# A change to a kernel

A Trainium2 kernel in Tile for eight cores. Each change is traced through the code before it is run; then its result is given, and at the end why.

## The kernel

This version passes the check below.

~~~python
import ml_dtypes
import numpy as np
from collections import deque
from contextlib import ExitStack
from concourse import bass, mybir
from concourse.libnrt import PhysicalAddress, logical_to_physical_core_id
from concourse.kernels.custom_comms.operand import get_peer_info
F32 = mybir.dt.float32
BF = mybir.dt.bfloat16
ALU = mybir.AluOpType
ACTF = mybir.ActivationFunctionType
AX = mybir.AxisListType
ET = mybir.EngineType
P = 128
SHIFT = 30.0
GROUPS = [list(range(8))]
def input_shard_spec():
    return {
        "x": (("core_a", "core_b"), "hbm", None),
        "ctx_768": (("core_a", "core_b"), "hbm", None),
    }
def _rope_tables():
    inv_freq = 1.0 / 10000.0 ** (np.arange(0, 32, 2, dtype=np.float32) / 32)
    t = np.arange(1024, dtype=np.float32)
    fr = np.einsum("i,j->ij", t, inv_freq).astype(np.float32)
    c, s = np.cos(fr), np.sin(fr)
    return np.ascontiguousarray(np.concatenate([c, c, -s, s], axis=-1).astype(ml_dtypes.bfloat16))
def _peer(arm, rank):
    base = arm.logical - arm.logical % 8
    phys = logical_to_physical_core_id(base + rank, arm.node_id_4)
    return get_peer_info(arm.pa, PhysicalAddress.from_phys(phys, node_id=arm.node_id_4))
def kernel(tc, ins, outs):
    nc = tc.nc
    out = outs[0]
    pid = nc.sync.partition_id()
    half = pid % 2
    x_d = ins["x"].rearrange("a t d -> (a t) d")
    ctx_d = ins["ctx_768"].rearrange("a t d -> (a t) d")
    rope = nc.inline_tensor(_rope_tables(), name="rope_tab")
    ident_d = nc.inline_tensor(np.eye(128).astype(ml_dtypes.bfloat16), name="ident_tab")
    with ExitStack() as es:
        sb = es.enter_context(tc.tile_pool(name="sb", bufs=1))
        wk2 = es.enter_context(tc.tile_pool(name="wk2", bufs=2))
        pP = es.enter_context(tc.tile_pool(name="pP", bufs=6))
        psS = es.enter_context(tc.psum_pool(name="psS", bufs=3))
        psA = es.enter_context(tc.psum_pool(name="psA", bufs=2))
        mhalf = sb.tile([P, 16], F32, name="mhalf")
        nc.gpsimd.memset(mhalf[:], -0.5)
        ident = sb.tile([P, P], BF, name="ident")
        gam = sb.tile([P, 4], F32, name="gam")
        bet = sb.tile([P, 4], F32, name="bet")
        nw = sb.tile([P, 4], F32, name="nw")
        bo = sb.tile([P, 512], BF, name="bo")
        x_sb = sb.tile([P, 4, 512], BF, name="x_sb")
        ctx_sb = sb.tile([P, 4, 384], BF, name="ctx_sb")
        wk_sb = sb.tile([P, 3, 1024], BF, name="wk_sb")
        wq_sb = sb.tile([P, 4, 1024], BF, name="wq_sb", tag="wq")
        wv_sb = sb.tile([P, 3, 1024], BF, name="wv_sb")
        wo_sb = sb.tile([P, 8, 512], BF, name="wo_sb")
        w1q_sb = sb.tile([P, 4, 512], BF, name="w1q_sb")
        w1kv_sb = sb.tile([P, 3, 1024], BF, name="w1kv_sb")
        w1o_sb = sb.tile([P, 4, 512], BF, name="w1o_sb")
        rtab = sb.tile([P, 4, 4, 16], BF, name="rtab")
        x_r = x_d[:, :].rearrange("(n p) d -> p n d", p=P)
        ctx_r = ctx_d[:, :].rearrange("(n p) d -> p n d", p=P)
        wk_r = ins["L0_xattn_Wk"].rearrange("(k p) n -> p k n", p=P)
        wq_r = ins["L0_xattn_Wq"].rearrange("(k p) n -> p k n", p=P)
        wv_r = ins["L0_xattn_Wv"].rearrange("(k p) n -> p k n", p=P)
        nc.sync.dma_start(x_sb[:, 0:2, :], x_r[:, 0:2, :])
        nc.scalar.dma_start(ident[:], ident_d[:, :])
        nc.scalar.dma_start(ctx_sb[:], ctx_r)
        with nc.allow_non_contiguous_dma(reason="small"):
            nc.gpsimd.dma_start(gam[:], ins["L0_xattn_gamma"].rearrange("(k p) -> p k", p=P))
            nc.gpsimd.dma_start(bet[:], ins["L0_xattn_beta"].rearrange("(k p) -> p k", p=P))
            nc.gpsimd.dma_start(nw[:], ins["L1_xattn_norm_w"].rearrange("(k p) -> p k", p=P))
        nc.sync.dma_start(wk_sb[:, :, 0:256], wk_r[:, :, 0:256])
        nc.scalar.dma_start(wq_sb[:, :, 0:256], wq_r[:, :, 0:256])
        nc.sync.dma_start(wv_sb[:, :, 0:512], wv_r[:, :, 0:512])
        nc.sync.dma_start(wk_sb[:, :, 256:1024], wk_r[:, :, 256:1024])
        nc.sync.dma_start(wq_sb[:, :, 256:1024], wq_r[:, :, 256:1024])
        nc.sync.dma_start(x_sb[:, 2:4, :], x_r[:, 2:4, :])
        nc.sync.dma_start(wv_sb[:, :, 512:1024], wv_r[:, :, 512:1024])
        nc.sync.dma_start(bo[:], ins["L0_xattn_bo"].rearrange("(o n) -> o n", o=1).broadcast_to([P, 512]))
        nc.sync.dma_start(rtab[:].rearrange("p n a b -> p n (a b)"),
                          rope[bass.ds(half * 512, 512), :].rearrange("(n p) c -> p n c", p=P))
        nc.sync.dma_start(w1kv_sb[:], ins["L1_xattn_wkv"].rearrange("(k p) n -> p k n", p=P))
        nc.sync.dma_start(wo_sb[:], ins["L0_xattn_Wo"].rearrange("(k p) n -> p k n", p=P))
        nc.sync.dma_start(w1q_sb[:], ins["L1_xattn_wq"].rearrange("(k p) n -> p k n", p=P))
        nc.sync.dma_start(w1o_sb[:], ins["L1_xattn_wout"].rearrange("(k p) n -> p k n", p=P))
        KN, VN = 4 * 512, 4 * 8 * 65
        ctxT = sb.tile([P, 3, 512], BF, name="ctxT")
        hT = sb.tile([P, 4, 512], BF, name="hT", tag="hT")
        KVo = [sb.tile([P, KN + VN], BF, name=f"KVo{g}") for g in range(2)]
        KVr = [sb.tile([P, KN + VN], BF, name=f"KVr{g}") for g in range(2)]
        QT = sb.tile([P, 8, 512], BF, name="QT")
        part = sb.tile([P, 8, 260], F32, name="part", tag="part")
        O = sb.tile([P, 4, 1024], BF, name="O", tag="O")
        OT = sb.tile([P, 8, 512], BF, name="OT", tag="OT")
        x1 = sb.tile([P, 4, 512], F32, name="x1")
        K1N, V1N = 4 * 512, 4 * 16 * 33
        KV1o = sb.tile([P, K1N + V1N], BF, name="KV1o")
        KV1r = sb.tile([P, K1N + V1N], BF, name="KV1r")
        Q1z = sb.tile([P, 4, 4, 2, 128], BF, name="Q1z")
        q1t = sb.tile([P, 4, 2, 512], BF, name="q1t")
        k1n = sb.tile([P, 4, 512], BF, name="k1n")
        D0 = sb.tile([P, 16, 4], F32, name="D0")
        D1 = sb.tile([P, 4, 16], F32, name="D1")
        def kt_ap(t, g, p4):
            return t[g][:, p4 * 512:(p4 + 1) * 512]
        def v_ap(t, g):
            return t[g][:, KN:KN + VN].rearrange("p (k h d) -> p k h d", k=4, d=65)
        def v1_ap(t):
            return t[:, K1N:K1N + V1N].rearrange("p (k h d) -> p k h d", k=4, d=33)
        for g in range(2):
            nc.vector.memset(v_ap(KVo, g)[:, :, :, 64:65], 1.0)
        nc.vector.memset(v1_ap(KV1o)[:, :, :, 32:33], 1.0)
        def ring(name, shape, dt):
            return psS.tile(shape, dt, name=name, tag="S")
        def ecopy(eng, dst, src):
            if eng == "a":
                nc.scalar.copy(dst, src)
            else:
                nc.vector.tensor_copy(dst, src)
        st = sb.tile([P, 4, 6], F32, name="st")
        mv = sb.tile([P, 4, 2], F32, name="mv")
        rstd = sb.tile([P, 4], F32, name="rstd")
        xh = sb.tile([P, 4, 512], BF, name="xh", tag="xh")
        def layernorm(b):
            for n in (2 * b, 2 * b + 1):
                nc.vector.bn_stats(st[:, n, :], x_sb[:, n, :])
                nc.vector.bn_aggr(mv[:, n, :], st[:, n, :])
            sl = slice(2 * b, 2 * b + 2)
            nc.vector.tensor_scalar(rstd[:, sl], mv[:, sl, 1], 1e-5, None, ALU.add)
            nc.gpsimd.tensor_tensor(rstd[:, sl], rstd[:, sl], mhalf[:, 0:2], ALU.pow)
            for n in (2 * b, 2 * b + 1):
                nc.vector.tensor_scalar(xh[:, n, :], x_sb[:, n, :], mv[:, n, 0:1], rstd[:, n:n + 1],
                                        ALU.subtract, ALU.mult)
        layernorm(0)
        def t_ctx():
            ps = ring("tp", [P, 2048], BF)
            for k in range(3):
                for n in range(4):
                    nc.tensor.transpose(ps[:, (k * 4 + n) * P:(k * 4 + n + 1) * P],
                                        ctx_sb[:, n, k * P:(k + 1) * P], ident[:])
            nc.scalar.copy(ctxT[:].rearrange("p k c -> p (k c)"), ps[:, 0:1536])
        def t_h(b, acts):
            ps = ring("tp", [P, 1024], BF)
            for k in range(4):
                for n in range(2):
                    nc.tensor.transpose(ps[:, (k * 2 + n) * P:(k * 2 + n + 1) * P],
                                        xh[:, 2 * b + n, k * P:(k + 1) * P], ident[:])
            for k in range(4):
                o, i = hT[:, k, b * 256:(b + 1) * 256], ps[:, k * 256:(k + 1) * 256]
                if k in acts:
                    nc.scalar.activation(o, i, ACTF.Identity, bias=bet[:, k:k + 1], scale=gam[:, k:k + 1])
                else:
                    nc.vector.tensor_scalar(o, i, gam[:, k:k + 1], bet[:, k:k + 1], ALU.mult, ALU.add)
        def q_proj(b, p0, np_, e):
            ps = ring("qp", [P, 4, 256], F32)
            for i in range(np_):
                p = p0 + i
                for k in range(4):
                    nc.tensor.matmul(ps[:, i, :], lhsT=wq_sb[:, k, p * P:(p + 1) * P],
                                     rhs=hT[:, k, b * 256:(b + 1) * 256], start=(k == 0), stop=(k == 3))
            ecopy(e, QT[:, p0:p0 + np_, b * 256:(b + 1) * 256], ps[:, 0:np_, :])
        def k_proj(p0, e):
            ps = ring("kp", [P, 2, 512], F32)
            for i in range(2):
                p = p0 + i
                for k in range(3):
                    nc.tensor.matmul(ps[:, i, :], lhsT=wk_sb[:, k, p * P:(p + 1) * P],
                                     rhs=ctxT[:, k, :], start=(k == 0), stop=(k == 2))
            o = (p0 % 4) * 512
            ecopy(e, KVo[p0 // 4][:, o:o + 1024], ps[:].rearrange("p a c -> p (a c)"))
        def v_proj(kt0, g, e):
            ps = ring("vp", [P, 2, 512], F32)
            for i in range(2):
                kt = kt0 + i
                for k in range(3):
                    nc.tensor.matmul(ps[:, i, :], lhsT=ctxT[:, k, kt * P:(kt + 1) * P],
                                     rhs=wv_sb[:, k, g * 512:(g + 1) * 512], start=(k == 0), stop=(k == 2))
            ecopy(e, v_ap(KVo, g)[:, kt0:kt0 + 2, :, 0:64], ps[:].rearrange("p a (h d) -> p a h d", d=64))
        def ot_tr(b):
            ps = ring("otp", [P, 8, 256], BF)
            for p in range(8):
                for n in range(2):
                    nc.tensor.transpose(ps[:, p, n * P:(n + 1) * P], O[:, 2 * b + n, p * P:(p + 1) * P], ident[:])
            nc.vector.tensor_copy(OT[:, :, b * 256:(b + 1) * 256], ps[:])
        rst = sb.tile([P, 4, 6], F32, name="rst")
        rmv = sb.tile([P, 4, 2], F32, name="rmv")
        rr = sb.tile([P, 4], F32, name="rr")
        xn = sb.tile([P, 4, 512], BF, name="xn", tag="xh")
        xnT = sb.tile([P, 4, 512], BF, name="xnT", tag="hT")
        def wo_proj(q):
            ps = ring("wo", [P, 512], F32)
            for p in range(8):
                nc.tensor.matmul(ps[:], lhsT=OT[:, p, q * P:(q + 1) * P], rhs=wo_sb[:, p, :],
                                 start=(p == 0), stop=(p == 7))
            nc.vector.scalar_tensor_tensor(x1[:, q, :], ps[:], 0.125, x1[:, q, :], ALU.mult, ALU.add)
            nc.vector.bn_stats(rst[:, q, :], x1[:, q, :])
            nc.vector.bn_aggr(rmv[:, q, :], rst[:, q, :])
            nc.vector.scalar_tensor_tensor(rr[:, q:q + 1], rmv[:, q, 0:1], rmv[:, q, 0:1], rmv[:, q, 1:2],
                                           ALU.mult, ALU.add)
            nc.vector.tensor_scalar(rr[:, q:q + 1], rr[:, q:q + 1], 1e-5, None, ALU.add)
            nc.gpsimd.tensor_tensor(rr[:, q:q + 1], rr[:, q:q + 1], mhalf[:, 0:1], ALU.pow)
            nc.vector.tensor_scalar(xn[:, q, :], x1[:, q, :], rr[:, q:q + 1], None, ALU.mult)
        def xn_tr(b):
            ps = ring("tp", [P, 1024], BF)
            for k in range(4):
                for n in range(2):
                    nc.tensor.transpose(ps[:, (k * 2 + n) * P:(k * 2 + n + 1) * P],
                                        xn[:, 2 * b + n, k * P:(k + 1) * P], ident[:])
            nc.vector.tensor_copy(xnT[:, :, b * 256:(b + 1) * 256], ps[:].rearrange("p (k c) -> p k c", k=4))
        def rope_norm(raw, tab, writes, qscale):
            t1 = wk2.tile([P, 512], BF, name="t1", tag="t1")
            t2 = wk2.tile([P, 512], BF, name="t2", tag="t2")
            ss = wk2.tile([P, 16], F32, name="ss", tag="ss")
            rn = wk2.tile([P, 16], F32, name="rn", tag="rn")
            rnb = wk2.tile([P, 16], BF, name="rnb", tag="rnb")
            r4 = raw[:].rearrange("p (h a d) -> p h a d", a=2, d=16)
            o4 = t2[:].rearrange("p (h a d) -> p h a d", a=2, d=16)
            cosb = tab[:, 0:2, :].rearrange("p a d -> p (a d)").unsqueeze(1).broadcast_to([P, 16, 32])
            nsb = tab[:, 2, :].unsqueeze(1).broadcast_to([P, 16, 16])
            psb = tab[:, 3, :].unsqueeze(1).broadcast_to([P, 16, 16])
            nc.vector.tensor_tensor(t1[:].rearrange("p (h d) -> p h d", d=32),
                                    raw[:].rearrange("p (h d) -> p h d", d=32), cosb, ALU.mult)
            nc.vector.tensor_tensor(o4[:, :, 0, :], r4[:, :, 1, :], nsb, ALU.mult)
            nc.vector.tensor_tensor(o4[:, :, 1, :], r4[:, :, 0, :], psb, ALU.mult)
            nc.vector.tensor_tensor(t1[:], t1[:], t2[:], ALU.add)
            nc.vector.tensor_tensor(t2[:], t1[:], t1[:], ALU.mult)
            nc.vector.tensor_reduce(ss[:], t2[:].rearrange("p (h d) -> p h d", d=32), AX.X, ALU.add)
            nc.vector.tensor_scalar(ss[:], ss[:], 1e-24, qscale, ALU.max, ALU.mult)
            nc.gpsimd.tensor_tensor(rn[:], ss[:], mhalf[:], ALU.pow)
            nc.vector.tensor_copy(rnb[:], rn[:])
            writes(t1, rnb)
        def kv1_proj(kt, e):
            ps = ring("k1p", [P, 2, 512], F32)
            for i in range(2):
                for k in range(3):
                    nc.tensor.matmul(ps[:, i, :], lhsT=ctxT[:, k, kt * P:(kt + 1) * P],
                                     rhs=w1kv_sb[:, k, i * 512:(i + 1) * 512], start=(k == 0), stop=(k == 2))
            def wr(t1, rnb):
                nc.vector.tensor_tensor(k1n[:, kt, :].rearrange("p (h d) -> p h d", d=32),
                                        t1[:].rearrange("p (h d) -> p h d", d=32),
                                        rnb[:].unsqueeze(2).broadcast_to([P, 16, 32]), ALU.mult)
            kv = wk2.tile([P, 512], BF, name="raw", tag="raw")
            nc.vector.tensor_copy(kv[:], ps[:, 0, :])
            ecopy(e, v1_ap(KV1o)[:, kt, :, 0:32], ps[:, 1, :].rearrange("p (h d) -> p h d", d=32))
            rope_norm(kv, rtab[:, kt], wr, 1.0)
        def k1_tr():
            ps = ring("k1t", [P, 2048], BF)
            for t in range(4):
                for j in range(4):
                    nc.tensor.transpose(ps[:, (t * 4 + j) * P:(t * 4 + j + 1) * P],
                                        k1n[:, j, t * P:(t + 1) * P], ident[:])
            nc.vector.tensor_copy(KV1o[:, 0:K1N], ps[:])
        def q1_proj(q):
            ps = ring("q1p", [P, 512], F32)
            for k in range(4):
                nc.tensor.matmul(ps[:], lhsT=xnT[:, k, q * P:(q + 1) * P], rhs=w1q_sb[:, k, :],
                                 start=(k == 0), stop=(k == 3))
            def wr(t1, rnb):
                for par in range(2):
                    nc.vector.tensor_tensor(
                        q1t[:, q, par, :].rearrange("p (h a d) -> p h a d", a=2, d=32)[:, :, par, :],
                        t1[:].rearrange("p (h a d) -> p h a d", a=2, d=32)[:, :, par, :],
                        rnb[:].rearrange("p (h a) -> p h a", a=2)[:, :, par].unsqueeze(2).broadcast_to([P, 8, 32]),
                        ALU.mult)
            raw = wk2.tile([P, 512], BF, name="raw", tag="raw")
            nc.vector.tensor_copy(raw[:], ps[:])
            rope_norm(raw, rtab[:, q], wr, 1.0 / 32.0)
        def q1_tr(q):
            ps = ring("q1tp", [P, 1024], BF)
            for i in range(8):
                t, par = i // 2, i % 2
                nc.tensor.transpose(ps[:, i * P:(i + 1) * P], q1t[:, q, par, t * P:(t + 1) * P], ident[:])
            nc.vector.tensor_copy(Q1z[:, q].rearrange("p t a c -> p (t a c)"), ps[:])
        O1 = sb.tile([P, 4, 512], BF, name="O1", tag="xh")
        O1T = sb.tile([P, 4, 512], BF, name="O1T", tag="hT")
        yb = sb.tile([P, 4, 512], BF, name="yb")
        evs = {}
        def o1_tr(q):
            ps = ring("o1t", [P, 512], BF)
            for k in range(4):
                nc.tensor.transpose(ps[:, k * P:(k + 1) * P], O1[:, q, k * P:(k + 1) * P], ident[:])
            nc.vector.tensor_copy(O1T[:, :, q * P:(q + 1) * P], ps[:].rearrange("p (k c) -> p k c", k=4))
        def w1o_proj(q):
            ps = ring("w1o", [P, 512], F32)
            for k in range(4):
                nc.tensor.matmul(ps[:], lhsT=O1T[:, k, q * P:(q + 1) * P], rhs=w1o_sb[:, k, :],
                                 start=(k == 0), stop=(k == 3))
            nc.vector.tensor_tensor(yb[:, q, :], ps[:], x1[:, q, :], ALU.add)
        o5 = out.rearrange("b (h n p) d -> (b h) n p d", h=2, p=P)
        def send_out(q):
            ev = sb.tile([P, 8, 512], BF, name=f"ev{q}", tag=("wq", "part", "OT", "O")[q])
            with tc.collective(replica_groups=GROUPS, shared_outs=[ev[:]], sems=1, stream=f"out{q}") as cc:
                inc = cc.remote_dma_broadcast_einops(ev[:], yb[:, q, :], remote_sem=cc.sems[0],
                                                     repeat="R p f -> S p R f")
                cc.wait_inc(cc.sems[0], inc, acquire=[ev[:]])
            nc.sync.dma_start(o5[:, q, :, :].rearrange("r p d -> p r d"), ev[:])
        def pair_send(pieces, name):
            with tc.collective(replica_groups=GROUPS, shared_outs=[d[:] for d, _ in pieces],
                               sems=len(pieces), stream=name) as cc:
                for arm in tc.SwitchCoreId([ET.Pool], n=128):
                    pr = _peer(arm, (arm.logical % 8) ^ 1)
                    for (d, s), sem in zip(pieces, cc.sems):
                        cc.remote_dma(d[:], s[:], remote_sem=sem, pid=pr.peer_pid, routing_id=pr.peer_routing_id,
                                      dma_engine_mask=pr.peer_dma_mask)
                        cc.wait_inc(sem, bin(pr.peer_dma_mask).count("1"), acquire=[d[:]])
        chunks = []
        for p in range(8):
            for kp in range(2):
                chunks.append(("A", 0, p, kp))
        for p in range(8):
            for kp in range(2, 4):
                chunks.append(("B", 0, p, kp))
        for p in range(8):
            for kp in range(4):
                chunks.append(("C", 1, p, kp))
        for q in range(4):
            for tp in range(2):
                for kt in range(8):
                    chunks.append(("D", q, tp, kt))
        n = len(chunks)
        st_S, st_P, acc = {}, {}, {}
        def src0(kt):
            return (KVo, kt) if kt < 4 else (KVr, kt - 4)
        def S(i):
            kind, b, u, kk = chunks[i]
            s = psS.tile([P, 2, 512], F32, name="S", tag="S")
            if kind != "D":
                for j in range(2):
                    T, kt = src0(2 * kk + j)
                    for h in range(2):
                        r = slice(64 * h, 64 * h + 64)
                        nc.tensor.matmul(s[:, h, j * 256:(j + 1) * 256],
                                         lhsT=kt_ap(T, u // 4, u % 4)[r, kt * P:(kt + 1) * P],
                                         rhs=QT[r, u, b * 256:(b + 1) * 256], start=True, stop=True,
                                         skip_group_check=True)
            else:
                T, kt = (KV1o, kk) if kk < 4 else (KV1r, kk - 4)
                for h in range(2):
                    r = slice(64 * h, 64 * h + 64)
                    for tt in range(2):
                        c = (2 * u + tt) * 512 + kt * P
                        nc.tensor.matmul(s[:, h, tt * 256:(tt + 1) * 256], lhsT=T[r, c:c + P],
                                         rhs=Q1z[r, b, 2 * u + tt].rearrange("p a c -> p (a c)"),
                                         start=True, stop=True, skip_group_check=True)
            st_S[i] = s
        def E(i):
            kind = chunks[i][0]
            pt = pP.tile([P, 2, 512], BF, name="Pt", tag="Pt")
            nc.scalar.activation(pt[:], st_S.pop(i)[:], ACTF.Exp, bias=(0.0 if kind == "D" else -SHIFT))
            st_P[i] = pt
        def A(i):
            kind, b, u, kk = chunks[i]
            pt = st_P.pop(i)
            if kind != "D":
                first, last = kk == (2 if kind == "B" else 0), kk == (1 if kind == "A" else 3)
                if first:
                    acc[0] = psA.tile([P, 512], F32, name="acc", tag="acc")
                a = acc[0]
                for j in range(2):
                    T, kt = src0(2 * kk + j)
                    for h in range(2):
                        for q in range(2):
                            o = (h * 2 + q) * 65
                            nc.tensor.matmul(a[:, o:o + 65],
                                             lhsT=pt[:, h, j * 256 + q * P:j * 256 + (q + 1) * P],
                                             rhs=v_ap(T, u // 4)[:, kt, 2 * (u % 4) + h, :],
                                             start=(first and j == 0 and h == 0 and q == 0),
                                             stop=(last and j == 1), skip_group_check=True)
                if last:
                    if kind == "A":
                        nc.vector.tensor_copy(part[:, u, :], a[:, 0:260])
                        return
                    tot = wk2.tile([P, 260], F32, name="tot", tag="tot")
                    if kind == "B":
                        nc.vector.tensor_tensor(tot[:], a[:, 0:260], part[:, u, :], ALU.add)
                    else:
                        nc.vector.tensor_copy(tot[:], a[:, 0:260])
                    tv = tot[:].rearrange("p (h q d) -> p h q d", h=2, d=65)
                    dsl = D0[:, 2 * u:2 * u + 2, 2 * b:2 * b + 2]
                    rc = wk2.tile([P, 2, 2], F32, name="rc", tag="rc")
                    nc.vector.tensor_copy(dsl, tv[:, :, :, 64])
                    nc.vector.reciprocal(rc[:], dsl)
                    nc.vector.tensor_tensor(
                        O[:, 2 * b:2 * b + 2, u * P:(u + 1) * P].rearrange("p q (h d) -> p h q d", h=2),
                        tv[:, :, :, 0:64], rc[:].unsqueeze(3).broadcast_to([P, 2, 2, 64]), ALU.mult)
            else:
                if kk == 0:
                    acc[0] = psA.tile([P, 512], F32, name="acc", tag="acc")
                a = acc[0]
                T, kt = (KV1o, kk) if kk < 4 else (KV1r, kk - 4)
                for i in range(8):
                    tt, h, par = i // 4, (i // 2) % 2, i % 2
                    c = tt * 256 + par * P
                    nc.tensor.matmul(a[:, i * 33:(i + 1) * 33], lhsT=pt[:, h, c:c + P],
                                     rhs=v1_ap(T)[:, kt, 8 * u + i, :],
                                     start=(kk == 0 and i == 0), stop=(kk == 7), skip_group_check=True)
                if kk == 7:
                    tot = wk2.tile([P, 264], F32, name="tot1", tag="tot1")
                    nc.vector.tensor_copy(tot[:], a[:, 0:264])
                    tv = tot[:].rearrange("p (h d) -> p h d", d=33)
                    dsl = D1[:, b, 8 * u:8 * u + 8]
                    rc = wk2.tile([P, 8], F32, name="rc1", tag="rc1")
                    nc.vector.tensor_copy(dsl, tv[:, :, 32])
                    nc.vector.reciprocal(rc[:], dsl)
                    nc.vector.tensor_tensor(
                        O1[:, b, u * 256:(u + 1) * 256].rearrange("p (h d) -> p h d", d=32),
                        tv[:, :, 0:32], rc[:].unsqueeze(2).broadcast_to([P, 8, 32]), ALU.mult)
        man = tc.manual_schedule(engines={ET.PE, ET.Activation})
        man.__enter__()
        def late_prep():
            nc.gpsimd.memset(q1t[:], 0.0)
            for n in range(4):
                nc.gpsimd.tensor_tensor(x1[:, n, :], x_sb[:, n, :], bo[:], ALU.add)
            for k in range(4):
                nc.gpsimd.tensor_scalar(w1q_sb[:, k, :], w1q_sb[:, k, :], nw[:, k:k + 1], 0.0, ALU.mult, ALU.add)
        t_ctx()
        k_proj(0, "a")
        t_h(0, (1, 3))
        q_proj(0, 0, 2, "v")
        tasks = deque()
        def add(d, fn, *a):
            tasks.append((d, lambda: fn(*a)))
        add(-1, v_proj, 0, 0, "v")
        add(-1, v_proj, 2, 0, "a")
        add(-1, k_proj, 2, "v")
        add(0, q_proj, 0, 2, 2, "a")
        add(0, lambda: layernorm(1))
        add(1, k_proj, 4, "v")
        add(1, late_prep)
        add(2, q_proj, 0, 4, 4, "a")
        add(2, v_proj, 0, 1, "v")
        add(3, v_proj, 2, 1, "a")
        add(3, k_proj, 6, "v")
        add(4.5, lambda: pair_send([(KVr[g], KVo[g]) for g in range(2)], "kv0"))
        add(6, t_h, 1, ())
        add(7, q_proj, 1, 0, 4, "a")
        add(8, q_proj, 1, 4, 4, "v")
        for kt in range(4):
            add(10 + 2 * kt, kv1_proj, kt, "v")
        add(18, k1_tr)
        add(18.6, lambda: pair_send([(KV1r, KV1o)], "kv1"))
        add(18, ot_tr, 0)
        add(20, wo_proj, 0)
        add(22, wo_proj, 1)
        add(24, xn_tr, 0)
        add(25, q1_proj, 0)
        add(26, q1_proj, 1)
        add(28, q1_tr, 0)
        add(29, q1_tr, 1)
        add(34, ot_tr, 1)
        add(35, wo_proj, 2)
        add(37, wo_proj, 3)
        add(39, xn_tr, 1)
        add(40, q1_proj, 2)
        add(41, q1_proj, 3)
        add(43, q1_tr, 2)
        add(44, q1_tr, 3)
        for q in range(3):
            add(42 + 8 * q, o1_tr, q)
            add(43 + 8 * q, w1o_proj, q)
            add(43 + 8 * q, send_out, q)
        for j in (0, 1):
            S(j)
            E(j)
        while tasks[0][0] < 0:
            tasks.popleft()[1]()
        nper = n // 2
        for m in range(nper):
            for j in (2 * m + 2, 2 * m + 3):
                if j < n:
                    S(j)
                    E(j)
            for j in (2 * m, 2 * m + 1):
                A(j)
            while tasks and tasks[0][0] <= m:
                tasks.popleft()[1]()
        while tasks:
            tasks.popleft()[1]()
        o1_tr(3)
        w1o_proj(3)
        send_out(3)
        man.__exit__(None, None, None)
~~~

## The check

Each version is built for the chip and then run in the instruction-level simulator with its race detector on. The run must end, and the outputs must be finite and agree with the reference within bounds. A version can fail by a data race, a semaphore race, a deadlock, NaN or inf, wrong values, a read of memory that it has not written, or a refusal by the build. The simulator fills memory that was never written with NaN and refuses most reads of bytes that still belong to an earlier tile. Tile gives a tile its slot at its first write; tiles of one tag take their slots in the order in which the code first writes them, while other ready work may be reordered; a deadlock over slots is found when the kernel is built. The race detector takes semaphore waits and drains, with what follows from them, as order. Queue order serves between TensorE's matmuls and transposes, except in the row-tile case below; on another engine it does not order a compute instruction's write after an earlier compute instruction's read, whatever the distance. It also counts as data races, when nothing orders them, two engines on one PSUM bank and 32-partition quadrant, reads included; two matmuls from different row tiles of one tiling mode into one bank and quadrant; and two Pool instructions in which different Q7 cores both read or both write the same 16 partitions, the cores being counted from each operand's start partition. A wait on an engine's compute instruction covers its earlier compute instructions. Most reads of SBUF or PSUM bytes last written under another tensor's name are refused, padding included.

## Change 1, to the kernel above

~~~diff
--- before.py
+++ after.py
@@ -47,8 +47,8 @@
         mhalf = sb.tile([P, 16], F32, name="mhalf")
         nc.gpsimd.memset(mhalf[:], -0.5)
         ident = sb.tile([P, P], BF, name="ident")
-        gam = sb.tile([P, 4], F32, name="gam")
-        bet = sb.tile([P, 4], F32, name="bet")
+        gb = sb.tile([P, 8], F32, name="gb")
+        gam, bet = gb[:, 0:4], gb[:, 4:8]
         nw = sb.tile([P, 4], F32, name="nw")
         bo = sb.tile([P, 512], BF, name="bo")
         x_sb = sb.tile([P, 4, 512], BF, name="x_sb")
@@ -66,13 +66,13 @@
         wk_r = ins["L0_xattn_Wk"].rearrange("(k p) n -> p k n", p=P)
         wq_r = ins["L0_xattn_Wq"].rearrange("(k p) n -> p k n", p=P)
         wv_r = ins["L0_xattn_Wv"].rearrange("(k p) n -> p k n", p=P)
+        small = sb.tile([P, 12], BF, name="small")
         nc.sync.dma_start(x_sb[:, 0:2, :], x_r[:, 0:2, :])
         nc.scalar.dma_start(ident[:], ident_d[:, :])
         nc.scalar.dma_start(ctx_sb[:], ctx_r)
         with nc.allow_non_contiguous_dma(reason="small"):
-            nc.gpsimd.dma_start(gam[:], ins["L0_xattn_gamma"].rearrange("(k p) -> p k", p=P))
-            nc.gpsimd.dma_start(bet[:], ins["L0_xattn_beta"].rearrange("(k p) -> p k", p=P))
-            nc.gpsimd.dma_start(nw[:], ins["L1_xattn_norm_w"].rearrange("(k p) -> p k", p=P))
+            nc.sync.dma_start(small[:, 0:4], ins["L0_xattn_gamma"].rearrange("(k p) -> p k", p=P))
+            nc.sync.dma_start(small[:, 4:8], ins["L0_xattn_beta"].rearrange("(k p) -> p k", p=P))
         nc.sync.dma_start(wk_sb[:, :, 0:256], wk_r[:, :, 0:256])
         nc.scalar.dma_start(wq_sb[:, :, 0:256], wq_r[:, :, 0:256])
         nc.sync.dma_start(wv_sb[:, :, 0:512], wv_r[:, :, 0:512])
@@ -80,6 +80,8 @@
         nc.sync.dma_start(wq_sb[:, :, 256:1024], wq_r[:, :, 256:1024])
         nc.sync.dma_start(x_sb[:, 2:4, :], x_r[:, 2:4, :])
         nc.sync.dma_start(wv_sb[:, :, 512:1024], wv_r[:, :, 512:1024])
+        with nc.allow_non_contiguous_dma(reason="small"):
+            nc.sync.dma_start(small[:, 8:12], ins["L1_xattn_norm_w"].rearrange("(k p) -> p k", p=P))
         nc.sync.dma_start(bo[:], ins["L0_xattn_bo"].rearrange("(o n) -> o n", o=1).broadcast_to([P, 512]))
         nc.sync.dma_start(rtab[:].rearrange("p n a b -> p n (a b)"),
                           rope[bass.ds(half * 512, 512), :].rearrange("(n p) c -> p n c", p=P))
@@ -135,7 +137,10 @@
             for n in (2 * b, 2 * b + 1):
                 nc.vector.tensor_scalar(xh[:, n, :], x_sb[:, n, :], mv[:, n, 0:1], rstd[:, n:n + 1],
                                         ALU.subtract, ALU.mult)
+        man = tc.manual_schedule(engines={ET.PE, ET.Activation, ET.DVE, ET.Pool})
+        man.__enter__()
         layernorm(0)
+        nc.gpsimd.tensor_copy(gb[:], small[:, 0:8])
         def t_ctx():
             ps = ring("tp", [P, 2048], BF)
             for k in range(3):
@@ -211,11 +216,13 @@
                     nc.tensor.transpose(ps[:, (k * 2 + n) * P:(k * 2 + n + 1) * P],
                                         xn[:, 2 * b + n, k * P:(k + 1) * P], ident[:])
             nc.vector.tensor_copy(xnT[:, :, b * 256:(b + 1) * 256], ps[:].rearrange("p (k c) -> p k c", k=4))
+        later = deque()
+        def rope_fin():
+            later.popleft()()
         def rope_norm(raw, tab, writes, qscale):
             t1 = wk2.tile([P, 512], BF, name="t1", tag="t1")
             t2 = wk2.tile([P, 512], BF, name="t2", tag="t2")
             ss = wk2.tile([P, 16], F32, name="ss", tag="ss")
-            rn = wk2.tile([P, 16], F32, name="rn", tag="rn")
             rnb = wk2.tile([P, 16], BF, name="rnb", tag="rnb")
             r4 = raw[:].rearrange("p (h a d) -> p h a d", a=2, d=16)
             o4 = t2[:].rearrange("p (h a d) -> p h a d", a=2, d=16)
@@ -230,9 +237,8 @@
             nc.vector.tensor_tensor(t2[:], t1[:], t1[:], ALU.mult)
             nc.vector.tensor_reduce(ss[:], t2[:].rearrange("p (h d) -> p h d", d=32), AX.X, ALU.add)
             nc.vector.tensor_scalar(ss[:], ss[:], 1e-24, qscale, ALU.max, ALU.mult)
-            nc.gpsimd.tensor_tensor(rn[:], ss[:], mhalf[:], ALU.pow)
-            nc.vector.tensor_copy(rnb[:], rn[:])
-            writes(t1, rnb)
+            nc.gpsimd.tensor_tensor(rnb[:], ss[:], mhalf[:], ALU.pow)
+            later.append(lambda: writes(t1, rnb))
         def kv1_proj(kt, e):
             ps = ring("k1p", [P, 2, 512], F32)
             for i in range(2):
@@ -409,9 +415,8 @@
                     nc.vector.tensor_tensor(
                         O1[:, b, u * 256:(u + 1) * 256].rearrange("p (h d) -> p h d", d=32),
                         tv[:, :, 0:32], rc[:].unsqueeze(2).broadcast_to([P, 8, 32]), ALU.mult)
-        man = tc.manual_schedule(engines={ET.PE, ET.Activation})
-        man.__enter__()
         def late_prep():
+            nc.gpsimd.tensor_copy(nw[:], small[:, 8:12])
             nc.gpsimd.memset(q1t[:], 0.0)
             for n in range(4):
                 nc.gpsimd.tensor_tensor(x1[:, n, :], x_sb[:, n, :], bo[:], ALU.add)
@@ -441,28 +446,34 @@
         add(8, q_proj, 1, 4, 4, "v")
         for kt in range(4):
             add(10 + 2 * kt, kv1_proj, kt, "v")
-        add(18, k1_tr)
-        add(18.6, lambda: pair_send([(KV1r, KV1o)], "kv1"))
+            add(13 + 2 * kt, rope_fin)
         add(18, ot_tr, 0)
+        add(21, k1_tr)
+        add(21.6, lambda: pair_send([(KV1r, KV1o)], "kv1"))
         add(20, wo_proj, 0)
         add(22, wo_proj, 1)
         add(24, xn_tr, 0)
         add(25, q1_proj, 0)
         add(26, q1_proj, 1)
-        add(28, q1_tr, 0)
-        add(29, q1_tr, 1)
+        add(28, rope_fin)
+        add(29, rope_fin)
+        add(30, q1_tr, 0)
+        add(31, q1_tr, 1)
         add(34, ot_tr, 1)
         add(35, wo_proj, 2)
         add(37, wo_proj, 3)
         add(39, xn_tr, 1)
         add(40, q1_proj, 2)
         add(41, q1_proj, 3)
-        add(43, q1_tr, 2)
-        add(44, q1_tr, 3)
+        add(43, rope_fin)
+        add(44, rope_fin)
+        add(45, q1_tr, 2)
+        add(46, q1_tr, 3)
         for q in range(3):
             add(42 + 8 * q, o1_tr, q)
             add(43 + 8 * q, w1o_proj, q)
             add(43 + 8 * q, send_out, q)
+        tasks = deque(sorted(tasks, key=lambda t: t[0]))
         for j in (0, 1):
             S(j)
             E(j)
~~~

### Trace

1. The hunks in order.
 - `gam` and `bet` become slices of a new F32 tile `gb` [P, 8].
 - A BF tile `small` [P, 12] is added. Gamma and beta load into columns 0:8 on the sync queue.
 - The norm weight loads into columns 8:12, later on the same queue.
 - `manual_schedule` opens before `layernorm(0)` and its engine set grows from PE and Activation to PE, Activation, DVE and Pool. A Pool copy `small[:, 0:8]` to `gb` follows.
 - `rope_norm` loses `rn`. Pool writes `rnb` (BF) directly, and `writes(t1, rnb)` is put on a deque `later`, run by `rope_fin`.
 - `late_prep` copies `small[:, 8:12]` to `nw`.
 - The task list gains `rope_fin` entries, moves `k1_tr`, the "kv1" send and the `q1_tr` calls, and is then sorted by its number.

2. Does each `gb` and `small` byte have a writer before its read? Two DMAs write `small[:, 0:8]`, the Pool copy reads exactly those columns, and `t_h` reads `gam[:, k:k+1]` and `bet[:, k:k+1]`, which lie in `gb`. The third DMA writes 8:12 before `late_prep` reads them, and `nw` is written first there and then read as a scalar by the same engine. Tile generates the semaphores for these tracked accesses. The copies are SBUF to SBUF, legal on Pool, and no PSUM operand appears.

3. Are the sync DMAs legal? The Trainium skill's DMA page says a cast during DMA belongs to GpSimd only, so gamma, beta and the norm weight must already be bf16. Their dtype is not printed. `bo` and the weight matrices already load from sync or scalar into BF tiles, which fits bf16 inputs; the F32 targets explain the earlier use of Pool. No fault shown here.

4. Do the deferred writes keep their slots in order? `t1`, `rnb`, `raw` have two slots per tag. Sorted, the sequence is kv1_proj 0 (10), kv1_proj 1 (12), fin (13), kv1_proj 2 (14), fin (15), kv1_proj 3 (16), fin (17), ot_tr (18), fin (19). At 14 the third `t1` needs the first slot, whose last reader is the fin at 13. At 16 the fourth needs the second, read last at 15. The `q1_proj` pairs at 25 and 26 are finished at 28 and 29; those at 40 and 41 at 43 and 44. The deque is first in, first out, so each fin gets its own tile. No cycle arises here.

5. Do the moved tasks still precede their readers? `k1n` block 3 is written by the fin at 19, and `k1_tr` is at 21, its send at 21.6. S(64), the first "D" chunk, is issued at m = 31 and reads `Q1z[:, 0]`, written by `q1_tr(0)` at 30. S(80) is at m = 39 against 31; S(96) at m = 47 against 45; S(112) at m = 55 against 46. `KV1r` is first read at chunk 68, m = 33. All are ahead in code order.

6. DVE is now held in code order, which it was not before; so the freeing of a shared one-buffer tag must not need work that lies behind the next tile's first write in an engine's fixed order. Tag "hT": `xnT` is last read by `q1_proj(3)` at 41, and `O1T` is first written by `o1_tr(0)` at 42. That order holds. Tags "wq", "part", "OT" and "O" are taken by `ev0` to `ev3`: `ev0` at 43 follows the last read of `wq_sb` at 8, `ev1` at 51 follows the B chunks, `ev2` at 59 follows `wo_proj(3)` at 37, and `ev3` at the end follows `ot_tr(1)` at 34.

7. Tag "xh" has one slot in `sb` for `xh`, `xn` and `O1`. `xh` is last read by `t_h(1)` at 6 and `xn` first written by `wo_proj(0)` at 20, so that handover is sound. When is `O1` first written? The D chunks start at 64, and the first with `kk == 7` is chunk 64 + 7 = 71 (q = 0, tp = 0). `A(71)` runs at m = 35, because 2·35 + 1 = 71, and its last line is `nc.vector.tensor_tensor(O1[:, b, u * 256:(u + 1) * 256]...`.

8. When is `xn` finished with? `add(35, wo_proj, 2)` runs after the A calls of m = 35, as the task loop stands below them. It contains `nc.vector.tensor_scalar(xn[:, q, :], x1[:, q, :], ...)` for q = 2, and `wo_proj(3)` at 37 writes q = 3. `add(39, xn_tr, 1)` then reads `xn` rows 2 and 3 on PE. So `xn` cannot be released before PE's transposes of m = 39.

9. Does that close a cycle? `O1`'s first write on DVE needs the only "xh" slot, so it needs `xn_tr(1)` done. `xn_tr(1)` reads `xn[:, 2]` and `xn[:, 3]`, written by DVE in `wo_proj(2)` and `wo_proj(3)`. In the code those DVE writes stand after the `O1` write of `A(71)`. With `ET.DVE` in the manual set, DVE may not take them first. The `O1` write waits on the later DVE writes, and they wait behind it.

10. Is there an escape? Before the change only PE and Activation were manual, so the DVE `O1` write could be held back while `wo_proj(2)` and `wo_proj(3)` went ahead. So PE could reach `xn_tr(1)` without that `O1` write. That freedom is what the engine set removes. The sort changes nothing: 35, 37 and 39 all come after `A(71)`. A second "xh" slot is not there, since `sb` is built with `bufs=1`.

11. Pool order briefly: `layernorm(0)`'s power, the `gb` copy, `layernorm(1)`'s power, `late_prep`, the "kv0" send, then the rope powers. Each waits on earlier DVE or DMA work, so no further cycle shows.

12. Weighing: the slot handovers of step 4 and the index orders of step 5 hold, and the dtype question of step 3 is unproved. The cycle of steps 7 to 9 depends on no timing and exists on every schedule that keeps DVE in code order. A deadlock over slots is found when the kernel is built, so the forecast is a deadlock reported there, ahead of any numerical result.

Verdict before the run: it deadlocks (chance of passing: 8 in 100).

### Result

The version deadlocked.

~~~text
concourse.bass_interp.DeadlockException: Deadlock detected!
Tile O1_188 (needed by I-2641, InstTensorTensor from kernel.py::415) is waiting for a slot of tag 'xh' of pool 'sb' (bufs=1); all of that tag's slots are held by xn_186.
If the tiles on a line above must be live at the same time, raise bufs= for their tag or give some of them another tag.
Core 0, ins I-2651, InstTensorScalarPtr from kernel.py::204 deadlocked waiting for instruction I-2641, InstTensorTensor from kernel.py::415 to start in instruction I-2651
Core 0, ins I-2652, InstBNStats from kernel.py::205 deadlocked waiting for instruction I-2651, InstTensorScalarPtr from kernel.py::204 to complete in instruction I-2652
Core 0, ins I-2653, InstBNStatsAggregate from kernel.py::206 deadlocked waiting for instruction I-2652, InstBNStats from kernel.py::205 to complete in instruction I-2653
Core 0, ins I-2654, InstTensorScalarPtr from kernel.py::207 deadlocked waiting for instruction I-2653, InstBNStatsAggregate from kernel.py::206 to complete in instruction I-2654
Core 0, ins I-2655, InstTensorScalarPtr from kernel.py::209 deadlocked waiting for instruction I-2654, InstTensorScalarPtr from kernel.py::207 to complete in instruction I-2655
Core 0, ins I-2656, InstTensorTensor from kernel.py::210 deadlocked waiting for instruction I-2655, InstTensorScalarPtr from kernel.py::209 to complete in instruction I-2656
Core 0, ins I-2657, InstTensorScalarPtr from kernel.py::211 deadlocked waiting for instruction I-2656, InstTensorTensor from kernel.py::210 to complete in instruction I-2657
Core 0, ins I-2657, InstTensorScalarPtr from kernel.py::211 deadlocked waiting for instruction I-2651, InstTensorScalarPtr from kernel.py::204 to complete in instruction I-2657
Core 0, ins I-2657, InstTensorScalarPtr from kernel.py::211 deadlocked waiting for instruction I-2655, InstTensorScalarPtr from kernel.py::209 to start in instruction I-2657
Core 0, ins I-2728, InstTensorScalar
~~~

## Trying a fix

Steps 7 to 9 found it. O1_188, first written by I-2641 at line 415, needs the single 'xh' slot that xn_186 holds; I-2651 to I-2657, lines 204 to 211, belong to `wo_proj` and wait behind it. `k1n`, finished at 21, leaves an equal slot.

~~~diff
--- before.py
+++ after.py
@@ -105,5 +105,5 @@
         Q1z = sb.tile([P, 4, 4, 2, 128], BF, name="Q1z")
         q1t = sb.tile([P, 4, 2, 512], BF, name="q1t")
-        k1n = sb.tile([P, 4, 512], BF, name="k1n")
+        k1n = sb.tile([P, 4, 512], BF, name="k1n", tag="k1n")
         D0 = sb.tile([P, 16, 4], F32, name="D0")
         D1 = sb.tile([P, 4, 16], F32, name="D1")
@@ -282,5 +282,5 @@
                 nc.tensor.transpose(ps[:, i * P:(i + 1) * P], q1t[:, q, par, t * P:(t + 1) * P], ident[:])
             nc.vector.tensor_copy(Q1z[:, q].rearrange("p t a c -> p (t a c)"), ps[:])
-        O1 = sb.tile([P, 4, 512], BF, name="O1", tag="xh")
+        O1 = sb.tile([P, 4, 512], BF, name="O1", tag="k1n")
         O1T = sb.tile([P, 4, 512], BF, name="O1T", tag="hT")
         yb = sb.tile([P, 4, 512], BF, name="yb")
~~~

`k1_tr` reads `k1n` last at 21, before `A(71)` first writes `O1` at m = 35, so the new handover follows code order. Tag "xh" keeps only `xh`, read last at 6, and `xn`, written from 20. Both tiles are [P, 4, 512] BF, so SBUF use does not grow. The other shared tags also hand over in order. The remaining risk is a race or bound that the build deadlock hid. Chance of passing: 87 in 100.

The patched version passed the check.

The run confirms that the build finds no slot deadlock once `O1` takes the slot of `k1n`, and no other fault showed in the simulator; the patched version was not run on a chip. The patch cures the fault for the check and keeps the whole change. It gives up only holding `k1n` and `O1` live at once, which the code never needs. The code shows no second tag to mend.

## Why change 1 failed

The rule, from the code and the message: under a fixed order, the first write of a one-slot tag's next tile must not stand, on its engine, ahead of the old tile's last use or of work which that use needs.

The slot lines also stand in the passing kernel. There `engines={ET.PE, ET.Activation}` left DVE free to take the `wo_proj` work first; adding `ET.DVE` fixed code order.

On a chip. The build stops while the instructions are being ordered, so no program exists and nothing reaches a chip.

The trace in hindsight. The forecast was right, and steps 7 to 9 decided it. Step 3 rested on unprinted input dtypes; the patched version keeps those sync loads into BF tiles, so the build accepts them. Step 10's account of how the earlier kernel escaped is reasoning, and no run isolates it. Step 11 is inexact: its Pool list leaves out the `ALU.pow` of each `wo_proj`, one of which is I-2656 in the message and waits within the deadlock, and the "kv0" send also waits on ScalarE copies into `KVo`, not only on DVE or DMA work. The slot handovers of step 4 and the "hT" order of step 6 are unchanged in the patched version, which passed.

To carry over. When an engine is added to `manual_schedule`, list each tag whose slots are reused, and check that no engine held in code order has the next tile's first write ahead of the last use of the tile whose slot it takes, or ahead of work which that use needs, also through other engines.
